# Start-up reorder: PE warm-up matmuls, later slot table, earlier shared-gate transposes, new weight-cut schedule, last expert store split over two queues

A Trainium2 kernel in raw Bass, reviewed for correctness before it was run.

## The reference

~~~python
import numpy as np
import jax
import jax.numpy as jnp
def _softmax(x, axis=-1):
    return jax.nn.softmax(x, axis=axis)
def _gelu(x):
    return jax.nn.gelu(x, approximate=True)
def _silu(x):
    return jax.nn.silu(x)
def _sigmoid(x):
    return jax.nn.sigmoid(x)
def _layernorm(x, axis=-1, eps=1e-05):
    m = jnp.mean(x, axis=axis, keepdims=True)
    v = jnp.var(x, axis=axis, keepdims=True)
    return (x - m) / jnp.sqrt(v + eps)
def _scatter_add(tgt, idx, src, axis=0):
    return tgt.at[idx].add(src)
def _segment_sum(src, seg, n):
    return jax.ops.segment_sum(src, seg, n)
kernel_name = 'mk_cond_resid_d2_seqx_r4_6b2098'
def setup_inputs(seed: int=0):
    np.random.seed(seed)
    _w = jnp.asarray
    def _rec_inputs():
        import jax
        import jax.numpy as jnp
        _rk = jax.random.key(seed)
        x = -0.0003929 + 0.9999 * jax.random.normal(jax.random.fold_in(_rk, 1), (128, 64, 256), jnp.float32)
        _lenS = 64 - jax.random.randint(jax.random.fold_in(_rk, 7), (128,), 0, max(1, 64 // 4) + 1, jnp.int32)
        _lenS2 = 64 - jax.random.randint(jax.random.fold_in(_rk, 8), (128,), 0, max(1, 64 // 4) + 1, jnp.int32)
        itok_B_0_2 = jax.random.randint(jax.random.fold_in(_rk, 11), (128,), 0, 3, jnp.int32)
        condB_zX = jax.random.uniform(jax.random.fold_in(_rk, 12), (128,), jnp.float32, 0.0, 0.983423)
        condB_zY = jax.random.uniform(jax.random.fold_in(_rk, 13), (128,), jnp.float32, 0.0, 0.979075)
        condB_zR = jax.random.uniform(jax.random.fold_in(_rk, 14), (128,), jnp.float32, 0.0, 0.9968)
        return (x, itok_B_0_2, condB_zX, condB_zY, condB_zR)
    x, itok_B_0_2, condB_zX, condB_zY, condB_zR = _rec_inputs()
    def _L0_cond_setup():
        import jax, jax.numpy as jnp
        import numpy as np
        B, S, D, F, E = (8, 512, 256, 1024, 5)
        def _dense(x, wi_, wo_):
            return jax.nn.relu(x @ wi_) @ wo_
        key = jax.random.key(seed)
        ks = jax.random.split(key, 9)
        sc = 0.02
        return {'hidden_states': jax.random.normal(ks[0], (B, S, D), jnp.float32), 'type_label': jax.random.randint(ks[1], (B,), 0, E, jnp.int32), 'wi': jax.random.normal(ks[2], (E, D, F), jnp.float32) * sc, 'wo': jax.random.normal(ks[3], (E, F, D), jnp.float32) * sc, 'swi': jax.random.normal(ks[4], (2, D, F), jnp.float32) * sc, 'swo': jax.random.normal(ks[5], (2, F, D), jnp.float32) * sc, 'g1': jax.random.normal(ks[6], (3 * D, D), jnp.float32) * sc, 'g2': jax.random.normal(ks[7], (D, 3), jnp.float32) * sc}
    _L0_cond_all = _L0_cond_setup()
    _L0_cond_in = {k: v for k, v in _L0_cond_all.items() if k in ('wi', 'wo', 'swi', 'swo', 'g1', 'g2')}
    del _L0_cond_all
    def _L1_cond_setup():
        import jax, jax.numpy as jnp
        import numpy as np
        key = jax.random.key(seed)
        k1, k2, k3, k4 = jax.random.split(key, 4)
        B, H, W = (64, 256, 256)
        return {'y': jax.random.uniform(k1, (B, H, W), dtype=jnp.float32), 'zX': jax.random.uniform(k2, (B, 1), dtype=jnp.float32), 'zY': jax.random.uniform(k3, (B, 1), dtype=jnp.float32), 'zR': jax.random.uniform(k4, (B, 1), dtype=jnp.float32), 'dx': 1, 'dy': 1}
    _L1_cond_all = _L1_cond_setup()
    _L1_cond_in = {k: v for k, v in _L1_cond_all.items() if k in ()}
    del _L1_cond_all
    return {'x': x, 'itok_B_0_2': itok_B_0_2, 'condB_zX': condB_zX, 'condB_zY': condB_zY, 'condB_zR': condB_zR, 'L0_cond_wi': _L0_cond_in['wi'], 'L0_cond_wo': _L0_cond_in['wo'], 'L0_cond_swi': _L0_cond_in['swi'], 'L0_cond_swo': _L0_cond_in['swo'], 'L0_cond_g1': _L0_cond_in['g1'], 'L0_cond_g2': _L0_cond_in['g2']}
def reference(x, itok_B_0_2, condB_zX, condB_zY, condB_zR, L0_cond_wi, L0_cond_wo, L0_cond_swi, L0_cond_swo, L0_cond_g1, L0_cond_g2):
    import jax
    import jax.numpy as jnp
    def _L0_cond_ref(hidden_states, type_label, wi, wo, swi, swo, g1, g2):
        import jax, jax.numpy as jnp
        import numpy as np
        B, S, D, F, E = (8, 512, 256, 1024, 5)
        def _dense(x, wi_, wo_):
            return jax.nn.relu(x @ wi_) @ wo_
        x = hidden_states
        s0 = _dense(x, swi[0], swo[0])
        s1 = _dense(x, swi[1], swo[1])
        wi_sel = wi[type_label]
        wo_sel = wo[type_label]
        h = jax.nn.relu(jnp.einsum('bsd,bdf->bsf', x, wi_sel))
        eo = jnp.einsum('bsf,bfd->bsd', h, wo_sel)
        gate_in = jnp.concatenate([eo[:, 0], s0[:, 0], s1[:, 0]], axis=-1)
        w = jax.nn.softmax(jax.nn.relu(gate_in @ g1) @ g2, axis=-1)
        w = w[:, :, None, None]
        return eo * w[:, 0] + s0 * w[:, 1] + s1 * w[:, 2]
    def _L1_cond_ref(y, zX, zY, zR, dx, dy):
        import jax, jax.numpy as jnp
        import numpy as np
        yp_x = jnp.pad(y, ((0, 0), (0, 0), (1, 1)), mode='reflect')
        lap_x = (yp_x[:, :, :-2] - 2.0 * y + yp_x[:, :, 2:]) / (dx * dx)
        yp_y = jnp.pad(y, ((0, 0), (1, 1), (0, 0)), mode='reflect')
        lap_y = (yp_y[:, :-2, :] - 2.0 * y + yp_y[:, 2:, :]) / (dy * dy)
        du_dt = zX[:, :, None] * lap_x + zY[:, :, None] * lap_y + zR[:, :, None] * y * (1.0 - y)
        return du_dt
    x = x + _L0_cond_ref(x, itok_B_0_2, L0_cond_wi, L0_cond_wo, L0_cond_swi, L0_cond_swo, L0_cond_g1, L0_cond_g2)
    x = x + _L1_cond_ref(x, condB_zX[:, None], condB_zY[:, None], condB_zR[:, None], 1, 1)
    return x
_drawn_inputs = setup_inputs
def setup_inputs(seed=0):
    import zlib
    import numpy as np
    out = dict(_drawn_inputs(seed))
    spreads = {}
    factors = {'L0_cond_g1': 8.0, 'L0_cond_g2': 8.0}
    for name, (base, spread) in spreads.items():
        noise = np.random.default_rng([zlib.crc32(name.encode()), seed]).standard_normal(out[name].shape)
        drawn = base * np.exp(spread * noise) if base else spread * noise
        out[name] = jnp.asarray(drawn.astype(out[name].dtype))
    for name, factor in factors.items():
        out[name] = (out[name] * factor).astype(out[name].dtype)
    return out
~~~

## The kernel before

This version passed the check below.

Parts that the change does not touch are left out, as marked.

~~~python
from contextlib import ExitStack
import concourse.bass as bass
from concourse import mybir
F32 = mybir.dt.float32
F32R = mybir.dt.float32r
I32 = mybir.dt.int32
ALU = mybir.AluOpType
ACT = mybir.ActivationFunctionType
AX_X = mybir.AxisListType.X
NS, S, D, F, E = 128, 64, 256, 1024, 5
NC = F // 128
NBIG, NSMALL, NTINY = 13, 5, 4
NU = NBIG + NSMALL + NTINY
NSLOT = 8 * NBIG + 4 * NSMALL + 2 * NTINY
UNIT_ORDER = "BBTBBSBTBSBBTBSBSBTBSB"
UNIT_SIZE = {"B": 8, "S": 4, "T": 2}
SLOT_BASE = {"B": 0, "S": 8 * NBIG, "T": 8 * NBIG + 4 * NSMALL}
UNITS = [(SLOT_BASE[_k] + UNIT_SIZE[_k] * UNIT_ORDER[:_i].count(_k), UNIT_SIZE[_k]) for _i, _k in enumerate(UNIT_ORDER)]
NT = NS // 8
HRING = 3
NH = 4
LAG = 2
ROWS_AT = 3
LAST_ORDER = (0, 3, 1, 2)
PRE, EXP, SH = "pre", "exp", "sh"
PASSES = ([(PRE, i) for i in range(2)] + [(EXP, u) for u in range(NU)] +
          [(SH, 2 * t + b) for t in range(NT) for b in range(2)])
FIRST = 2 + NU
NP = len(PASSES)
CHUNKS = [(n, c) for n in range(NP) for c in range(NC)]
G = len(CHUNKS)
def width(n):
    kind, i = PASSES[n]
    return 128 if kind == PRE else 512 if kind == SH else S * UNITS[i][1]
def blocks(n):
    return width(n) // 128
def tile_of(n):
    kind, i = PASSES[n]
    return 0 if kind == PRE else 1 + i if kind == EXP else 1 + NU + i // 2
def block_order(n):
    return LAST_ORDER if n == NP - 1 else range(blocks(n))
ACC = {}
for _n in range(NP):
    for _j in block_order(_n):
        ACC[_n, _j] = len(ACC) + 1
def acc_before(n, j):
    return max([ACC[m, j] for m in range(n) if (m, j) in ACC], default=0)
def tile_parts(n, c):
    if n == 0 or n >= FIRST - 1:
        return []
    tile = tile_of(n) + 1
    big = UNITS[tile - 1][1] == 8
    if c == (4 if n == 1 else 3):
        return [(tile, 0 if big else None)]
    return [(tile, 1)] if c == (5 if n == 1 else 6) and big else []
T_ORDER = ["counts"]
for _n, _c in CHUNKS:
    if (_n, _c) == (0, ROWS_AT):
        T_ORDER.append("rows")
    T_ORDER += tile_parts(_n, _c)
    if (_n, _c) == (2, 6):
        T_ORDER.append("gate s")
    if (_n, _c) == (FIRST, 6):
        T_ORDER.append("gate e")
    if (_n, _c) == (FIRST, 7):
        T_ORDER.append("hidden")
    if (_n, _c) == (FIRST + 1, 0):
        T_ORDER.append("logits")
    if (_n, _c) == (FIRST + 1, 1):
        T_ORDER.append("spread")
T_AT = {key: i + 1 for i, key in enumerate(T_ORDER)}
XT_ORDER = [key for key in T_ORDER if isinstance(key, tuple)]
XT_AT = {key: i + 1 for i, key in enumerate(XT_ORDER)}
def next_tile(n, c):
    if c != 4 or n < FIRST - 1 or n >= NP - 2:
        return None
    if n == FIRST - 1:
        return 0
    t, b = PASSES[n][1] // 2, PASSES[n][1] % 2
    return t + 1 if b == 1 else None
LAST_PASS = {tile_of(n): n for n in range(NP)}
def tile_last(tile):
    return (tile, 1) if (tile, 1) in T_AT else (tile, None)
FIRST_CUTS = {(0, 3): (0, 0), (0, 4): (0, 2), (0, 5): (0, 1), (0, 6): (0, 3), (0, 7): (1, 0), (1, 1): (1, 1), (1, 5): (2, 0),
              (1, 6): (2, 2), (2, 1): (2, 1), (2, 2): (2, 3), (2, 4): (1, 3), (2, 7): (1, 2)}
def cuts_at(n, c):
    out = [FIRST_CUTS[n, c]] if (n, c) in FIRST_CUTS else []
    at = {2: 0, 4: 2} if 2 <= n < 1 + NU and UNITS[n - 2][1] == 2 else {2: 0, 4: 2, 5: 1, 7: 3}
    if 2 <= n < 1 + NU and c in at:
        out.append((n + 1, at[c]))
    if 3 <= n <= 1 + NU and UNITS[n - 3][1] == 2 and c < 2:
        out.append((n, 1 + 2 * c))
    return out
def low_parts_at(n, c):
    if n < 2:
        return cuts_at(n, c)
    return cuts_at(n, c - 1) if c else cuts_at(n - 1, NC - 1) if n > 2 else []
CUT_ORDER = [k for n, c in CHUNKS for k in cuts_at(n, c)]
CUT_HI = {k: i + 1 for i, k in enumerate(CUT_ORDER)}
CUT_LO = CUT_HI
def slots_of(u):
    return UNITS[u]
class Tally:
    def __init__(self, sem):
        self.sem = sem
        self.n = 0
    def up(self, k=1):
        self.n += k
        return self.sem, k
def cond_resid_program(nc, x, itok, zx, zy, zr, wi, wo, swi, swo, g1, g2, out):
    eo_d = nc.dram_tensor("eo_scratch", (NS + NSLOT, S, D), F32, kind="Internal").ap()
    ctx = ExitStack()
    with ctx:
        def sb(name, shape, dt=F32, c=ctx):
            return c.enter_context(nc.sbuf_tensor(name, shape, dt))
        def sem(name):
            return ctx.enter_context(nc.semaphore(name))
        SWH = [sb(f"swh{i}", [128, 2, F], F32R) for i in range(2)]
        SWL = [sb(f"swl{i}", [128, 2, F], F32R) for i in range(2)]
        SWO = [sb(f"swo{i}", [128, NC, 2 * D], F32R) for i in range(2)]
        HH = sb("hh", [128, NH, 512], F32R)
        HL = sb("hl", [128, NH, 512], F32R)
        XH = [sb(f"xh{i}", [128, 1024], F32R) for i in range(2)]
        XL = [sb(f"xl{i}", [128, 1024], F32R) for i in range(2)]
        XF = sb("xf", [128, 2, 128])
        HF = sb("hf", [128, NH, 128])
        XS = [sb(f"xs{i}", [128, 4, D]) for i in range(2)]
        EO = [sb(f"eo{i}", [128, 4, D]) for i in range(2)]
        ident = sb("ident", [128, 128])
        ltri = sb("ltri", [128, 128])
        ones = sb("ones", [128, 128])
        rowi = sb("rowi", [128, NSLOT])
        b8 = sb("b8", [128, 128])
        outdef = sb("outdef", [1, NSLOT])
        pid = sb("pid", [128, 3], I32)
        pidf = sb("pidf", [128, 3])
# ... lines 137 to 144 left out
        picked = sb("picked", [128, 7])
        msel = sb("msel", [128, NSLOT])
        rowf = sb("rowf", [1, 2, NSLOT])
        tab = sb("tab", [1, 3, NSLOT], I32)
        S01 = sb("s01", [128, 2, D])
        gT = sb("gT", [128, 6, 128])
# ... lines 151 to 153 left out
        WB = sb("wb", [128, 6, NT])
        NZ = sb("nz", [128, NT])
        C2 = sb("c2", [128, NT])
        with ExitStack() as early:
            EWH = [sb(f"ewh{i}", [128, 2, F], F32R, early) for i in range(2)]
            EWL = [sb(f"ewl{i}", [128, 2, F], F32R, early) for i in range(2)]
            EWO = [sb(f"ewo{i}", [128, NC, 2 * D], F32R, early) for i in range(2)]
            RW = [sb(f"rw{i}", [128, 1024], F32, early) for i in range(4)]
        EI = [sb(f"ei{i}", [128, 4, D]) for i in range(2)]
        Y = [sb(f"y{i}", [128, 6, D]) for i in range(2)]
        SS = sb("ss", [128, 4, D])
        QQ = sb("qq", [128, 4, D])
        OT = [sb(f"ot{i}", [128, 4, D]) for i in range(2)]
# ... lines 167 to 172 left out
        hbank = [ctx.enter_context(nc.psum_tensor(f"hbank{i}", [128, 512], F32)) for i in range(HRING)]
        tbank = ctx.enter_context(nc.psum_tensor("tbank", [128, 512], F32))
        acc = [ctx.enter_context(nc.psum_tensor(f"acc{i}", [128, 512], F32)) for i in range(4)]
# ... lines 176 to 180 left out
        acc_hi = sem("acc_hi")
        acc_free = sem("acc_free")
        t_prod = sem("t_prod")
        t_hi = sem("t_hi")
# ... lines 185 to 195 left out
        x_in = [sem(f"x_in{i}") for i in range(2)]
        eo_out = [sem(f"eo_out{i}") for i in range(2)]
        dve_seq = sem("dve_seq")
        quad = sem("quad")
        gate_exp = sem("gate_exp")
        consts = sem("consts")
        lapx = sem("lapx")
        itok_in = sem("itok_in")
# ... lines 204 to 209 left out
        XB, XZ = RW[0:2], RW[2]
# ... lines 211 to 224 left out
        def raw(ws, p):
            flat = (QQ, OT[0], EO[1], EO[0])[p][:].rearrange("q j d -> q (j d)") if ws == 1 else RW[p][:]
            return flat.rearrange("q (k f) -> q k f", k=2) if p < 2 else flat.rearrange("q (c d) -> q c d", c=4)
        def cut_parts(ws, p):
# ... lines 229 to 237 left out
        def h_free(g):
            n, c = CHUNKS[g]
            if c == NC - 1:
                return acc_done, ACC[n, list(block_order(n))[-1]]
            return h_used, g + 1 - n
        def inner(t):
# ... lines 244 to 247 left out
        X_VAL = {}
        for tile in range(1 + NU + NT):
            x_slot[tile % 2] += 16 * (slots_of(tile - 1)[1] if 1 <= tile <= NU else 1)
            X_VAL[tile] = x_slot[tile % 2]
        st_slot = [0, 0]
        ST_VAL = {}
        for u in range(NU):
            st_slot[u % 2] += 16 * slots_of(u)[1]
            ST_VAL[u] = st_slot[u % 2]
        AT = {}
        block = ctx.enter_context(nc.Block())
        @block.vector
        def _(e):
            V = Tally(dve_seq)
# ... lines 262 to 264 left out
            e.memset(firsts[:, :, 0:1], 0.0).then_inc(*V.up())
            e.wait_ge(consts, 1)
            e.tensor_scalar(pid[:, 1:2], pid[:, 0:1], 7, None, ALU.bitwise_and).then_inc(*V.up())
            e.tensor_scalar(pid[:, 2:3], pid[:, 0:1], 3, None, ALU.logical_shift_right).then_inc(*V.up())
# ... lines 269 to 280 left out
            e.wait_ge(dve_seq, V.n)
            e.wait_ge(consts, 3)
            e.tensor_scalar(oneh[:], rowi[:, 0:E], cols[:, 2:3], None, ALU.is_equal).then_inc(*V.up())
            AT["oneh"] = V.n
# ... lines 285 to 288 left out
            e.wait_ge(x0_prod, 1)
            e.tensor_copy(XF[:].rearrange("p k n -> p (k n)"), acc[1][:, 0:256]).then_inc(x0_done, 1)
            e.wait_ge(t_free, T_AT["counts"])
            for a in range(3):
# ... lines 293 to 301 left out
            def first_units():
# ... lines 303 to 313 left out
                e.tensor_scalar(T(4), T(3), 4.0, None, ALU.mult).then_inc(*V.up())
                e.tensor_scalar(alone, alone, -1.0, float(NSLOT // 2 - 1), ALU.mult, ALU.add).then_inc(*V.up())
                e.wait_ge(dve_seq, V.n)
                e.tensor_scalar(base, tbl[:, 12, :], T(4), None, ALU.add).then_inc(*V.up())
# ... lines 318 to 340 left out
            def slot_table():
                e.wait_ge(t_prod, T_AT["rows"])
                e.tensor_copy(rowf[:].rearrange("p a n -> p (a n)"), tbank[0:1, 0:2 * NSLOT]).then_inc(*V.up())
                e.tensor_copy(tab[:, 2, :], tbank[0:1, 2 * NSLOT:3 * NSLOT]).then_inc(t_free, 1)
                e.wait_ge(dve_seq, V.n)
                e.tensor_copy(tab[:, 0, :], rowf[:, 0, :]).then_inc(*V.up())
                AT["samples"] = V.n
                e.wait_ge(consts, 7)
                e.scalar_tensor_tensor(rowf[:, 1, :], rowf[:, 1, :], 0.5, outdef[:],
                                       ALU.is_lt, ALU.mult).then_inc(*V.up())
                e.wait_ge(dve_seq, V.n)
                e.tensor_tensor(tab[:, 1, :], rowf[:, 0, :], rowf[:, 1, :], ALU.add).then_inc(*V.up())
                AT["targets"] = V.n
            def tile_low(tile, k):
# ... lines 355 to 363 left out
            def turn_tile(t):
                if t == 0:
                    e.wait_ge(*cut_done(1 + NU, 2))
                else:
                    e.wait_ge(xt_lo, t)
                e.wait_ge(xb_in[t % 2], 256 * (t // 2 + 1))
                e.transpose(XZ[:], XB[t % 2][:]).then_inc(xz_done, 1)
            def tile_low_whole(t):
                tile = 1 + NU + t
                e.wait_ge(xt_hi, t + 1)
                e.tensor_tensor(XL[tile % 2][:], XZ[:], XH[tile % 2][:].bitcast(F32), ALU.subtract).then_inc(xt_lo, 1)
# ... lines 375 to 423 left out
            def evacuate(n):
                kind, i = PASSES[n]
                if kind == PRE:
                    e.wait_ge(acc_done, ACC[n, 0])
                    e.tensor_copy(S01[:, i, :], acc[0][:, 0:D]).then_inc(acc_free, 1)
                    return
                for j in block_order(n):
                    e.wait_ge(acc_hi, ACC[n, j] - 2)
                    if kind == EXP:
                        dst = EO[i % 2][:, j, :]
                        e.tensor_tensor(dst, acc[j][:, D:2 * D], dst, ALU.add).then_inc(acc_free, 1)
                    else:
                        t, b = i // 2, i % 2
                        dst = EO[b][:, j, :]
                        e.scalar_tensor_tensor(dst, acc[j][:, D:2 * D], WB[:, 1 + b, t:t + 1], dst,
                                               ALU.mult, ALU.add).then_inc(acc_free, 1)
                    if n == NP - 1:
                        y = inner(NT - 1)[:, j, :]
                        e.wait_ge(acc_free, ACC[n, j])
                        e.wait_ge(dve_seq, V.n)
                        e.tensor_tensor(y, y, EO[1][:, j, :], ALU.add).then_inc(*V.up())
                        AT["last", j] = V.n
            def cut_low(ws, p):
# ... lines 447 to 449 left out
            def residual(t):
                tile = 1 + NU + t
                e.wait_ge(ei_in[t % 2], 16 * (t // 2 + 1))
                e.wait_ge(x_in[tile % 2], X_VAL[tile])
# ... lines 454 to 457 left out
            def add_shared(t, b):
                n = FIRST + 2 * t + b
                e.wait_ge(acc_free, ACC[n, 3])
                e.wait_ge(dve_seq, V.n)
                e.tensor_tensor(inner(t), inner(t), EO[b][:], ALU.add).then_inc(*V.up())
                AT["shared", t, b] = V.n
            def lap_x(t):
# ... lines 465 to 493 left out
                e.wait_ge(quad, NT - 1 + 4)
                e.tensor_tensor(QQ[:, 1:3, :], QQ[:, 1:3, :], y[:, 1:3, :], ALU.mult).then_inc(*V.up())
                e.wait_ge(lapx, 8)
                add_x(t)
                lap_y(t)
                e.wait_ge(o_out[t % 2], 16 * (t // 2))
                e.wait_ge(dve_seq, V.n)
                for a in range(2):
                    js = slice(2 * a, 2 * a + 2)
                    e.scalar_tensor_tensor(OT[t % 2][:, js, :], SS[:, js, :], WB[:, 4, t:t + 1], QQ[:, js, :],
                                           ALU.mult, ALU.add).then_inc(*V.up())
                    AT["result", t, a] = V.n
            for g in range(G + LAG):
                n, c = CHUNKS[g] if g < G else (NP, g - G)
                if (n, c) == (0, ROWS_AT):
                    slot_table()
                if g < G:
                    for tile, k in tile_parts(n, c):
                        tile_low(tile, k)
                    if next_tile(n, c) is not None:
                        turn_tile(next_tile(n, c))
                    if next_tile(n, c - 1) is not None:
                        tile_low_whole(next_tile(n, c - 1))
                if (n, c) == (2, 6):
                    e.wait_ge(t_prod, T_AT["gate s"])
                    e.tensor_copy(gT[:, 2:6, :].rearrange("p a n -> p (a n)"), tbank[:]).then_inc(t_free, 1)
                if (n, c) == (FIRST, 3):
                    gate_masks()
                if (n, c) == (FIRST, 6):
                    e.wait_ge(t_prod, T_AT["gate e"])
                    e.tensor_copy(gT[:, 0:2, :].rearrange("p a n -> p (a n)"), tbank[:, 0:256]).then_inc(t_free, 1)
                if (n, c) == (FIRST, 7):
                    e.wait_ge(t_prod, T_AT["hidden"])
                    e.tensor_scalar(z1[:].rearrange("p a n -> p (a n)"), tbank[:, 0:256], 0.0, None,
                                    ALU.max).then_inc(t_free, 1)
                if (n, c) == (FIRST + 1, 0):
                    gate_softmax()
                if (n, c) == (FIRST + 1, 1):
                    gate_spread()
                if g < G:
                    hidden_low(g)
                if (n, c) == (0, 0):
                    first_units()
                if (n, c) == (0, 1):
                    own_pair()
                if (n, c) == (0, 2):
                    own_slot()
# ... lines 541 to 544 left out
                        cut_low(ws, p)
                if FIRST <= n < NP:
                    t, b = PASSES[n][1] // 2, PASSES[n][1] % 2
                    if b == 1 and c == 2:
                        residual(t)
                    if b == 1 and c == 3:
                        add_shared(t, 0)
                    if b == 0 and t >= 1:
                        if c == 1:
                            add_shared(t - 1, 1)
                        if c == 2:
                            lap_x(t - 1)
                        if c == 3:
                            react(t - 1)
                        if c == 4:
                            add_x(t - 1)
                        if c == 5:
                            lap_y(t - 1)
                        if c == 6:
                            result(t - 1)
            last_tile(NT - 1)
        @block.tensor
        def _(e):
            e.wait_ge(consts, 4)
            e.wait_ge(dve_seq, AT["oneh"])
            e.matmul(tbank[:, 0:E], ltri[:], oneh[:], start=True, stop=True)
            e.matmul(tbank[:, E:2 * E], ones[:], oneh[:], start=True, stop=True).then_inc(t_prod, 1)
            e.wait_ge(consts, 5)
            e.wait_ge(x_in[0], X_VAL[0])
            e.transpose(acc[1][:, 0:128], XS[0][:, 0, 0:128], ident[:])
            e.transpose(acc[1][:, 128:256], XS[0][:, 0, 128:256], ident[:]).then_inc(x0_prod, 1)
            def slot_rows():
                e.wait_ge(t_free, T_AT["rows"] - 1)
                e.wait_ge(dve_seq, AT["msel"])
                for a in range(2):
                    e.matmul(tbank[0:1, a * NSLOT:(a + 1) * NSLOT], cols[:, a:a + 1], msel[:], start=True, stop=True)
                e.matmul(tbank[0:1, 2 * NSLOT:3 * NSLOT], cols[:, 2:3], msel[:], start=True,
                         stop=True).then_inc(t_prod, 1)
            def transposes(tile, k):
                src = XS[tile % 2]
                e.wait_ge(t_free, T_AT[tile, k] - 1)
                e.wait_ge(x_in[tile % 2], X_VAL[tile])
                if k is None:
                    js = UNITS[tile - 1][1] // 2
                    for kk in range(2):
                        for j in range(js):
                            at = (kk * js + j) * 128
# ... lines 592 to 605 left out
            def first_product(g):
# ... lines 607 to 611 left out
                if PASSES[n][0] == PRE:
# ... lines 613 to 617 left out
                    cs = slice(c % 4 * 128, (c % 4 + 1) * 128)
                    e.matmul(bank[:, 0:128], rw[:, 0, cs], XF[:, 0, :], start=True, stop=False)
                    e.matmul(bank[:, 0:128], rw[:, 1, cs], XF[:, 1, :], start=False, stop=True).then_inc(h_prod, 1)
                    return
                wh, wl, _ = weights(n)
# ... lines 623 to 640 left out
            def second_product(g):
# ... lines 642 to 644 left out
                if PASSES[n][0] == PRE:
                    if c == 0 and n > 0:
                        e.wait_ge(acc_free, acc_before(n, 0))
                    if c % 4 == 0:
                        e.wait_ge(w_in[n][2 + c // 4], 16)
                    e.matmul(acc[0][:, 0:D], HF[:, g % NH, :], raw(n, 2 + c // 4)[:, c % 4, :],
                             start=(c == 0), stop=last).then_inc(acc_done if last else h_used, 1)
                    return
                woc = weights(n)[2]
                if c % 4 == 0:
                    e.wait_ge(*cut_done(weight_set(n), 2 + c // 4))
                order = list(block_order(n))
                for j in order:
                    js = slice(j * 128, (j + 1) * 128)
                    if c == 0 and acc_before(n, j):
                        e.wait_ge(acc_free, acc_before(n, j))
                    e.matmul(acc[j][:, 0:2 * D], HH[:, g % NH, js], woc[:, c, :], start=(c == 0), stop=False)
                    m = e.matmul(acc[j][:, D:2 * D], HL[:, g % NH, js], woc[:, c, 0:D], start=False, stop=last)
                    if last:
                        m.then_inc(acc_done, 1)
                    elif j == order[-1]:
                        m.then_inc(h_used, 1)
            for g in range(G + LAG):
                n, c = CHUNKS[g] if g < G else (NP, g - G)
                if (n, c) == (0, ROWS_AT):
                    slot_rows()
                if g < G:
                    for tile, k in tile_parts(n, c):
                        transposes(tile, k)
                if (n, c) == (2, 6):
                    e.wait_ge(t_free, T_AT["gate s"] - 1)
                    e.wait_ge(acc_free, ACC[1, 0])
                    for a in range(2):
                        for k in range(2):
                            i = e.transpose(tbank[:, (2 * a + k) * 128:(2 * a + k + 1) * 128],
                                            S01[:, a, k * 128:(k + 1) * 128], ident[:])
                    i.then_inc(t_prod, 1)
                if (n, c) == (FIRST, 6):
                    e.wait_ge(t_free, T_AT["gate e"] - 1)
                    e.wait_ge(e0_in, 16)
                    e.transpose(tbank[:, 0:128], E0[:, 0:128], ident[:])
                    e.transpose(tbank[:, 128:256], E0[:, 128:256], ident[:]).then_inc(t_prod, 1)
                if (n, c) == (FIRST, 7):
                    gate_hidden()
                if (n, c) == (FIRST + 1, 0):
                    e.wait_ge(t_free, T_AT["logits"] - 1)
                    e.matmul(tbank[:, 0:3], z1[:, 0, :], g2s[:, 0, :], start=True, stop=False)
                    e.matmul(tbank[:, 0:3], z1[:, 1, :], g2s[:, 1, :], start=False, stop=True).then_inc(t_prod, 1)
                if (n, c) == (FIRST + 1, 1):
                    e.wait_ge(t_free, T_AT["spread"] - 1)
                    e.wait_ge(dve_seq, AT["gates"])
                    e.matmul(tbank[:, 0:6 * NT], selb[:], wx[:].rearrange("p a t -> p (a t)"), start=True,
                             stop=True).then_inc(t_prod, 1)
                if g < G:
                    first_product(g)
# ... lines 700 to 702 left out
        def _(e):
# ... lines 704 to 716 left out
            def tile_high_whole(t):
                tile = 1 + NU + t
                e.wait_ge(xz_done, t + 1)
                e.wait_ge(h_prod, (LAST_PASS[tile - 2] + 1) * NC)
# ... lines 721 to 728 left out
            def evacuate(n):
                kind, i = PASSES[n]
                for j in block_order(n):
                    if kind == EXP:
                        if j == 0 and i < 2:
                            e.wait_ge(*cut_done(1, 3 - i))
                        if j == 0 and i >= 2:
                            e.wait_ge(eo_out[i % 2], ST_VAL[i - 2])
                        e.wait_ge(acc_done, ACC[n, j])
                        e.activation(EO[i % 2][:, j, :], acc[j][:, 0:D], ACT.Copy).then_inc(acc_hi, 1)
                        continue
                    t, b = i // 2, i % 2
                    if j == 0 and t == 0:
                        e.wait_ge(eo_out[b], ST_VAL[NU - 1 if (NU - 1) % 2 == b else NU - 2])
                        e.wait_ge(t_free, T_AT["spread"])
                    if j == 0 and t >= 1:
                        e.wait_ge(dve_seq, AT["shared", t - 1, b])
                    e.wait_ge(acc_done, ACC[n, j])
                    e.activation(EO[b][:, j, :], acc[j][:, 0:D], ACT.Copy,
                                 scale=WB[:, 1 + b, t:t + 1]).then_inc(acc_hi, 1)
            def cut_high(ws, p):
                if ws < 2:
                    e.wait_ge(w_in[ws][p], 16)
                else:
                    e.wait_ge(u_in[p], 16 * (ws - 1))
                    if ws >= 4:
                        e.wait_ge(acc_done, ACC[ws - 2, blocks(ws - 2) - 1])
                e.activation(cut_parts(ws, p)[0], raw(ws, p), ACT.Copy).then_inc(w_hi, 1)
            def first_samples():
                e.wait_ge(t_free, T_AT["rows"])
                e.wait_ge(dve_seq, AT["samples"])
                for b in range(1, 8, 2):
                    e.reg_load(regs[b // 2], tab[0:1, 0, b:b + 1])
                    v = e.snap(regs[b // 2], min_val=0, max_val=NS - 1)
                    e.dma_start(XS[1][b:128:8, :, :], x[bass.ds(v, 1), :, :].rearrange("a (p j) d -> (a p) j d", p=16)) \
                        .then_inc(x_in[1], 16)
            def quadratic(t):
# ... lines 766 to 799 left out
        def _(e):
            reg = e.alloc_register("expert")
            e.iota(pid[:, 0:1], [[1, 1]], base=0, channel_multiplier=1).then_inc(consts, 1)
            e.memset(ones[:], 1.0).then_inc(consts, 1)
            e.iota(rowi[:], [[1, NSLOT]], base=0, channel_multiplier=0,
                   allow_small_or_imprecise_dtypes=True).then_inc(consts, 1)
            e.wait_ge(consts, 3)
            e.affine_select(out=ltri[:], in_=ones[:], compare_op=ALU.is_ge, fill=0.0, base=-1,
                            pattern=[[1, 128]], channel_multiplier=-1).then_inc(consts, 1)
            e.affine_select(out=ident[:], in_=ones[:], compare_op=ALU.is_equal, fill=0.0, base=0,
                            pattern=[[-1, 128]], channel_multiplier=1).then_inc(consts, 1)
            e.iota(b8[:], [[1, 8], [0, 16]], base=0, channel_multiplier=0,
                   allow_small_or_imprecise_dtypes=True).then_inc(consts, 1)
            e.iota(outdef[:], [[1, NSLOT]], base=NS, channel_multiplier=0,
                   allow_small_or_imprecise_dtypes=True).then_inc(consts, 1)
            def load_unit(u, pieces):
                ws = 2 + u
                e.reg_load(reg, tab[0:1, 2, slots_of(u)[0]:slots_of(u)[0] + 1])
                v = e.snap(reg, min_val=0, max_val=E - 1)
                a = wi[bass.ds(v, 1), :, :].rearrange("a (k p) f -> p (a k) f", p=128)
                b = wo[bass.ds(v, 1), :, :].rearrange("a (c p) d -> p (a c) d", p=128)
                for p in pieces:
                    e.wait_ge(*cut_done(0 if ws == 2 else ws - 1, p))
                    if ws == 2:
                        if p:
                            e.wait_ge(x_in[1], X_VAL[1])
                        g = 3 if p in (0, 2) else 7
                        if p < 2:
                            e.wait_ge(h_prod, g + 1)
                        else:
                            e.wait_ge(*h_free(g))
                    e.dma_start(raw(ws, p), piece_src(a, b, p)).then_inc(u_in[p], 16)
            e.wait_ge(t_free, T_AT["rows"])
            e.wait_ge(dve_seq, AT["samples"])
            load_unit(0, (0, 2, 1))
            load_unit(0, (3,))
            for u in range(1, NU):
                load_unit(u, (0, 2, 1, 3))
            t = NT - 1
            for j in LAST_ORDER:
                y = inner(t)[:, j, :]
                e.wait_ge(dve_seq, AT["last", j])
                e.wait_ge(dve_seq, AT["result", t - 1])
                e.tensor_tensor(SS[:, j, 1:D - 1], y[:, 0:D - 2], y[:, 2:D], ALU.add).then_inc(lapx, 1)
                e.tensor_tensor(SS[:, j, 0:D:D - 1], y[:, 1:D:D - 3], y[:, 1:D:D - 3], ALU.add).then_inc(lapx, 1)
        @block.sync
        def _(e):
            regs = [e.alloc_register(f"sample{k}") for k in range(4)]
            def table_value(row, slot, k, hi):
                e.reg_load(regs[k], tab[0:1, row, slot:slot + 1])
                return e.snap(regs[k], min_val=0, max_val=hi)
            def load_unit_x(u, part=None):
                tile = 1 + u
                s0, k = slots_of(u)
                if tile == 2:
                    e.wait_ge(x0_prod, 1)
                    e.wait_ge(x_in[1], X_VAL[1])
                if tile >= 3:
                    e.wait_ge(t_prod, T_AT[tile_last(tile - 2)])
                for b in part or range(k):
                    v = table_value(0, s0 + b, b % 4, NS - 1)
                    e.dma_start(XS[tile % 2][b:128:k, 0:k // 2, :],
                                x[bass.ds(v, 1), :, :].rearrange("a (p j) d -> (a p) j d", p=128 // k)) \
                        .then_inc(x_in[tile % 2], 16)
            def store_unit(u):
                s0, k = slots_of(u)
                n = 2 + u
                e.wait_ge(acc_free, ACC[n, blocks(n) - 1])
                for b in range(k):
                    v = table_value(1, s0 + b, b % 4, NS + NSLOT - 1)
                    e.dma_start(eo_d[bass.ds(v, 1), :, :].rearrange("a (p j) d -> (a p) j d", p=128 // k),
                                EO[u % 2][b:128:k, 0:k // 2, :]).then_inc(eo_out[u % 2], 16)
            def load_tile_x(t):
                tile = 1 + NU + t
                if t < 2:
                    e.wait_ge(t_prod, T_AT[tile_last(tile - 2)])
                else:
                    e.wait_ge(dve_seq, AT["residual", t - 2])
                e.dma_start(XS[tile % 2][:].rearrange("p j d -> p (j d)"), out_rows(x, t)).then_inc(x_in[tile % 2], 16)
            def load_tile_blocks(t):
                if t == 0:
                    e.wait_ge(*cut_done(1 + NU, 0))
                if t == 1:
                    e.wait_ge(*cut_done(1 + NU, 1))
                if t >= 2:
                    e.wait_ge(xz_done, t - 1)
                to = XB[t % 2][:].rearrange("p (j n) -> p j n", n=128)
                for q in range(4):
                    rows = x[8 * t + 2 * q:8 * t + 2 * q + 2, :, :].rearrange("b (m j) (k d) -> (b m) (j k) d", j=4, k=2)
                    for a in range(4):
                        e.dma_start(to[32 * a:32 * a + 32, :, 32 * q:32 * q + 32],
                                    rows[:, :, 32 * a:32 * a + 32]).then_inc(xb_in[t % 2], 16)
            def load_tile_eo(t):
                if t >= 2:
                    e.wait_ge(dve_seq, AT["residual", t - 2])
                e.dma_start(EI[t % 2][:].rearrange("p j d -> p (j d)"), out_rows(eo_d, t)).then_inc(ei_in[t % 2], 16)
            def shifted(t):
                y = Y[t % 2]
# ... lines 898 to 908 left out
            e.dma_start(XS[0][:, 0, :], x[:, 0, :]).then_inc(x_in[0], 16)
            for i in range(2):
                for p in (0, 2, 1, 3):
                    src = piece_src(swi[i].rearrange("(k p) f -> p k f", p=128),
                                    swo[i].rearrange("(c p) d -> p c d", p=128), p)
                    e.dma_start(raw(i, p), src).then_inc(w_in[i][p], 16)
            e.wait_ge(t_free, T_AT["rows"])
            e.wait_ge(dve_seq, AT["samples"])
            load_unit_x(0, range(0, 8, 2))
            load_unit_x(1)
            for a, z in enumerate((zx, zy, zr)):
                e.dma_start(vals[:, 3 + a:4 + a], col(z)).then_inc(z_in, 16)
            e.dma_start(g2s[:], g2.rearrange("(k p) d -> p k d", p=128)).then_inc(g_in, 16)
            e.wait_ge(dve_seq, AT["targets"])
            for u in range(NU):
                if u + 2 < NU:
                    load_unit_x(u + 2)
                elif u + 2 == NU:
                    load_tile_x(0)
                if u == NU - 1:
                    load_tile_blocks(0)
                if u >= 1:
                    store_unit(u - 1)
            store_unit(NU - 1)
            e.wait_ge(eo_out[0], ST_VAL[NU - 1 if NU % 2 else NU - 2])
            e.wait_ge(eo_out[1], ST_VAL[NU - 2 if NU % 2 else NU - 1])
            e.dma_start(E0[:], eo_d[0:NS, 0, :]).then_inc(e0_in, 16)
            e.dma_start(g1s[:], g1.rearrange("(k p) d -> p k d", p=128)).then_inc(g_in, 16)
            load_tile_eo(0)
            load_tile_x(1)
            load_tile_blocks(1)
            load_tile_eo(1)
            for t in range(1, NT):
                halos(t - 1)
                reflected(t - 1)
                if t + 1 < NT:
                    load_tile_blocks(t + 1)
                    load_tile_x(t + 1)
                    load_tile_eo(t + 1)
                e.wait_ge(dve_seq, AT["result", t - 1])
                e.dma_start(out_rows(out, t - 1),
                            OT[(t - 1) % 2][:].rearrange("p j d -> p (j d)")).then_inc(o_out[(t - 1) % 2], 16)
            t = NT - 1
            e.wait_ge(dve_seq, AT["last", 3])
            shifted(t)
            e.wait_ge(dve_seq, AT["last", 1])
            e.wait_ge(dve_seq, AT["last", 2])
# ... lines 956 to 962 left out
_INS = ["x", "itok_B_0_2", "condB_zX", "condB_zY", "condB_zR", "L0_cond_wi", "L0_cond_wo", "L0_cond_swi",
        "L0_cond_swo", "L0_cond_g1", "L0_cond_g2"]
def kernel(**inputs):
# ... lines 966 to 970 left out
    for name in _INS:
        a = np.ascontiguousarray(inputs[name])
        arrays[f"in_{name}"] = a
        args.append(nc.dram_tensor(f"in_{name}", a.shape, mybir.dt.from_np(a.dtype), kind="ExternalInput").ap())
    args.append(nc.dram_tensor("out_0", (NS, S, D), F32, kind="ExternalOutput").ap())
# ... lines 976 to 979 left out
~~~

## The change

The change shortens the start of the kernel and the handover from expert passes to shared passes. Fourteen throwaway matmuls on `ones` warm the PE clock while the constants are still being built. The slot table moves one chunk later, the first two pieces of the first expert unit's weights are cut ahead of the second shared set, and the gate transposes of the shared rows move from chunk (2, 6) to (2, 1). The last unit's eight stores to `eo_d` are shared between the sync and GpSimd queues.

~~~diff
--- before.py
+++ after.py
@@ -19,9 +19,10 @@
 NT = NS // 8
 HRING = 3
 NH = 4
 LAG = 2
-ROWS_AT = 3
+ROWS_AT = 4
+WARM = 14
 LAST_ORDER = (0, 3, 1, 2)
 PRE, EXP, SH = "pre", "exp", "sh"
 PASSES = ([(PRE, i) for i in range(2)] + [(EXP, u) for u in range(NU)] +
           [(SH, 2 * t + b) for t in range(NT) for b in range(2)])
@@ -57,9 +58,9 @@
 for _n, _c in CHUNKS:
     if (_n, _c) == (0, ROWS_AT):
         T_ORDER.append("rows")
     T_ORDER += tile_parts(_n, _c)
-    if (_n, _c) == (2, 6):
+    if (_n, _c) == (2, 1):
         T_ORDER.append("gate s")
     if (_n, _c) == (FIRST, 6):
         T_ORDER.append("gate e")
     if (_n, _c) == (FIRST, 7):
@@ -80,12 +81,12 @@
     return t + 1 if b == 1 else None
 LAST_PASS = {tile_of(n): n for n in range(NP)}
 def tile_last(tile):
     return (tile, 1) if (tile, 1) in T_AT else (tile, None)
-FIRST_CUTS = {(0, 3): (0, 0), (0, 4): (0, 2), (0, 5): (0, 1), (0, 6): (0, 3), (0, 7): (1, 0), (1, 1): (1, 1), (1, 5): (2, 0),
-              (1, 6): (2, 2), (2, 1): (2, 1), (2, 2): (2, 3), (2, 4): (1, 3), (2, 7): (1, 2)}
+FIRST_CUTS = {(0, 4): [(0, 0)], (0, 5): [(0, 2)], (0, 6): [(0, 1)], (0, 7): [(0, 3)], (1, 3): [(2, 0)], (1, 6): [(2, 2)],
+              (2, 0): [(1, 0)], (2, 1): [(1, 1), (2, 1)], (2, 2): [(2, 3)], (2, 4): [(1, 3)], (2, 7): [(1, 2)]}
 def cuts_at(n, c):
-    out = [FIRST_CUTS[n, c]] if (n, c) in FIRST_CUTS else []
+    out = list(FIRST_CUTS.get((n, c), ()))
     at = {2: 0, 4: 2} if 2 <= n < 1 + NU and UNITS[n - 2][1] == 2 else {2: 0, 4: 2, 5: 1, 7: 3}
     if 2 <= n < 1 + NU and c in at:
         out.append((n + 1, at[c]))
     if 3 <= n <= 1 + NU and UNITS[n - 3][1] == 2 and c < 2:
@@ -513,9 +514,9 @@
                     if next_tile(n, c) is not None:
                         turn_tile(next_tile(n, c))
                     if next_tile(n, c - 1) is not None:
                         tile_low_whole(next_tile(n, c - 1))
-                if (n, c) == (2, 6):
+                if (n, c) == (2, 1):
                     e.wait_ge(t_prod, T_AT["gate s"])
                     e.tensor_copy(gT[:, 2:6, :].rearrange("p a n -> p (a n)"), tbank[:]).then_inc(t_free, 1)
                 if (n, c) == (FIRST, 3):
                     gate_masks()
@@ -564,8 +565,11 @@
                             result(t - 1)
             last_tile(NT - 1)
         @block.tensor
         def _(e):
+            e.wait_ge(consts, 2)
+            for _ in range(WARM):
+                e.matmul(acc[3][:, 0:128], ones[:], ones[:], start=True, stop=True)
             e.wait_ge(consts, 4)
             e.wait_ge(dve_seq, AT["oneh"])
             e.matmul(tbank[:, 0:E], ltri[:], oneh[:], start=True, stop=True)
             e.matmul(tbank[:, E:2 * E], ones[:], oneh[:], start=True, stop=True).then_inc(t_prod, 1)
@@ -670,9 +674,9 @@
                     slot_rows()
                 if g < G:
                     for tile, k in tile_parts(n, c):
                         transposes(tile, k)
-                if (n, c) == (2, 6):
+                if (n, c) == (2, 1):
                     e.wait_ge(t_free, T_AT["gate s"] - 1)
                     e.wait_ge(acc_free, ACC[1, 0])
                     for a in range(2):
                         for k in range(2):
@@ -834,8 +838,16 @@
             load_unit(0, (0, 2, 1))
             load_unit(0, (3,))
             for u in range(1, NU):
                 load_unit(u, (0, 2, 1, 3))
+            u = NU - 1
+            s0, k = slots_of(u)
+            e.wait_ge(acc_free, ACC[2 + u, blocks(2 + u) - 1])
+            for b in range(1, k, 2):
+                e.reg_load(reg, tab[0:1, 1, s0 + b:s0 + b + 1])
+                v = e.snap(reg, min_val=0, max_val=NS + NSLOT - 1)
+                e.dma_start(eo_d[bass.ds(v, 1), :, :].rearrange("a (p j) d -> (a p) j d", p=128 // k),
+                            EO[u % 2][b:128:k, 0:k // 2, :]).then_inc(eo_out[u % 2], 16)
             t = NT - 1
             for j in LAST_ORDER:
                 y = inner(t)[:, j, :]
                 e.wait_ge(dve_seq, AT["last", j])
@@ -860,13 +872,13 @@
                     v = table_value(0, s0 + b, b % 4, NS - 1)
                     e.dma_start(XS[tile % 2][b:128:k, 0:k // 2, :],
                                 x[bass.ds(v, 1), :, :].rearrange("a (p j) d -> (a p) j d", p=128 // k)) \
                         .then_inc(x_in[tile % 2], 16)
-            def store_unit(u):
+            def store_unit(u, part=None):
                 s0, k = slots_of(u)
                 n = 2 + u
                 e.wait_ge(acc_free, ACC[n, blocks(n) - 1])
-                for b in range(k):
+                for b in part or range(k):
                     v = table_value(1, s0 + b, b % 4, NS + NSLOT - 1)
                     e.dma_start(eo_d[bass.ds(v, 1), :, :].rearrange("a (p j) d -> (a p) j d", p=128 // k),
                                 EO[u % 2][b:128:k, 0:k // 2, :]).then_inc(eo_out[u % 2], 16)
             def load_tile_x(t):
@@ -928,9 +940,9 @@
                 if u == NU - 1:
                     load_tile_blocks(0)
                 if u >= 1:
                     store_unit(u - 1)
-            store_unit(NU - 1)
+            store_unit(NU - 1, range(0, slots_of(NU - 1)[1], 2))
             e.wait_ge(eo_out[0], ST_VAL[NU - 1 if NU % 2 else NU - 2])
             e.wait_ge(eo_out[1], ST_VAL[NU - 2 if NU % 2 else NU - 1])
             e.dma_start(E0[:], eo_d[0:NS, 0, :]).then_inc(e0_in, 16)
             e.dma_start(g1s[:], g1.rearrange("(k p) d -> p k d", p=128)).then_inc(g_in, 16)
~~~

## The check

The check is the build for the chip, then a run in the instruction-level simulator with its race detector on. The run must end, and the outputs must be finite and agree with the reference within bounds. The ways it can end:

A. it passes
B. a data race: two accesses to the same memory (SBUF, PSUM or DRAM) that nothing orders, a PSUM bank conflict among them
C. a semaphore race: a wait that different increments can meet, or an increment or clear that is not ordered with a wait and can change what the wait sees
D. deadlock or hang: instructions wait on each other for ever, whether the build finds the cycle, the simulator stops, or the run times out
E. NaN or inf turns up in an output or on the way
F. wrong values: finite, but they differ from the reference by more than the check allows
G. a read of memory that was never written or still holds another tile's data, or an access out of bounds
H. the build refuses the kernel: no space, an operand or instruction that the hardware rules do not allow, or a check of the builder such as low-precision accumulation
I. the chip stops the program with an error

## The review, before the run

**Gate transposes at (2, 1): least trust.** In TensorE's loop the block for `(n, c) == (2, 1)` runs `e.wait_ge(acc_free, ACC[1, 0])` before `first_product(g)`. The lagged second product comes after that.

- `ACC[0, 0] = 1` and `ACC[1, 0] = 2`, since both PRE passes have one block. The wait needs `acc_free >= 2`.
- The only visible increments of `acc_free` are in the Vector `evacuate`. The second one is `evacuate(1)`, which first waits `e.wait_ge(acc_done, ACC[n, 0])`, that is `acc_done >= 2`.
- `acc_done` reaches 2 only on the last matmul of `second_product` for chunk (1, 7), g = 15.
- The loop runs `range(G + LAG)` with `LAG = 2`, so that product is issued in iteration g = 17. The call sits in the three left-out lines after `first_product(g)`; nothing earlier in the loop calls it.
- Chunk g = 17 is (2, 1), the iteration whose top now holds the wait.

TensorE therefore waits for an evacuation that needs a matmul TensorE has not yet issued. At the old place, (2, 6), g = 22, that product was five iterations past.

Vector closes a second cycle. At (2, 1) it waits `t_prod >= T_AT["gate s"]` near the top of the iteration. `evacuate(1)` appears to sit in the left-out lines 541 to 544, just before `cut_low`, in the same iteration. Even with TensorE's wait removed, its transposes would then read `S01[:, 1, :]` before it is written. (2, 2) is the earliest chunk that could work.

**T_ORDER bookkeeping.** "gate s" now falls between (1, 1) and (2, 0). Both engines visit it in that order and all values come from `T_AT`. The counting is consistent, so it does not lift the cycle.

**Warm-up matmuls.** They need only `ones`, covered by `consts >= 2`. They write `acc[3]`, which nobody reads before pass 2 opens it with `start=True`. The early x transposes use `acc[1]`. Safe.

**ROWS_AT = 4.** No tile parts exist for n = 0, so "rows" keeps its index after "counts". `AT["msel"]` is produced by (0, 2). Safe.

**FIRST_CUTS.** `cuts_at` now copies a list, and each (ws, p) key still occurs once.
- Pass 2 needs (2, 0) at its first chunk; it is cut at (1, 3).
- It needs (2, 1) at (2, 4); it is cut at (2, 1).
- It needs (2, 2) at loop position (2, 2); it is cut at (1, 6).
- It needs (2, 3) at loop position (2, 6); it is cut at (2, 2).
- `low_parts_at(2, 0)` is empty, and no cuts stand at (1, 7), so none is lost.
- EO[0] and EO[1] still wait for cuts (1, 3) and (1, 2).
- GpSimd's reloads follow `cut_done(0, p)` and the `h_prod` or `h_free` waits.

Safe.

**Split store of unit 21.**
- Unit 21 is big: sync stores b = 0, 2, 4, 6 and GpSimd stores 1, 3, 5, 7. The total on `eo_out[1]` is still 128.
- Sync waits for the full `ST_VAL` before reading `E0`, and ScalarE does before rewriting EO[1]. The earlier wait on `ST_VAL[19]` precedes unit 21's evacuation, so these increments cannot meet it.
- GpSimd waits `acc_free` for ACC[23, 3] before reading EO[1].
- It never waits `AT["targets"]` itself. Sync does, before the tile loads that feed `x_in`, TensorE, Vector and then that `acc_free`, so `tab[:, 1, :]` is ordered.
- Target rows are distinct, because unused slots go to NS + slot.
- The register bounds cover `NS + NSLOT - 1`.

**Numerics, shapes, space.** Dtypes and allocations are unchanged. The new DMA has the shape sync already used.

The program should stop at g = 17, before any output is written.

A 4%, B 2%, C 1%, D 90%, E 0.5%, F 0.5%, G 1%, H 1%, I 0%.
Forecast: D.

## The result

The version deadlocked.

~~~text
DeadlockException: Deadlock detected!
simulate(): machine quiescent with 60 timeline(s) still parked — deadlock:
  core 0 I-12542: parked on SemWait { wait: SyncWait { sync_type: semaphore, id: 107, ant_name: Some("t_prod"), wait_mode: sem_ge_imm, wait_value: Some(7), wait_reg: None }, receive_overhead_ns: 0 }
  core 0 I-15046: parked on SemWait { wait: SyncWait { sync_type: semaphore, id: 125, ant_name: Some("w_lo"), wait_mode: sem_ge_imm, wait_value: Some(9), wait_reg: None }, receive_overhead_ns: 8 }
  core 0 I-198: parked on SemWait { wait: SyncWait { sync_type: semaphore, id: 107, ant_name: Some("t_prod"), wait_mode: sem_ge_imm, wait_value: Some(5), wait_reg: None }, receive_overhead_ns: 7 }
  core 0 I-200: parked on DeviceAcquire { device: Engine { engine: DVE, component: WAIT_STAGE }, role: OTHER, parts: DeviceParts { mask: 65535, mode: 0 } }
  core 0 I-202: parked on DeviceAcquire { device: Engine { engine: DVE, component: WAIT_STAGE }, role: OTHER, parts: DeviceParts { mask: 65535, mode: 0 } }
  core 0 I-204: parked on DeviceAcquire { device: Engine { engine: DVE, component: WAIT_STAGE }, role: OTHER, parts: DeviceParts { mask: 65535, mode: 0 } }
  core 0 I-206: parked on DeviceAcquire { device: Engine { engine: DVE, component: WAIT_STAGE }, role: OTHER, parts: DeviceParts { mask: 65535, mode: 0 } }
  core 0 I-208: parked on DeviceAcquire { device: Engine { engine: DVE, component: WAIT_STAGE }, role: OTHER, parts: DeviceParts { mask: 65535, mode: 0 } }
  core 0 I-210: parked on DeviceAcquire { device: Engine { engine: DVE, component: WAIT_STAGE }, role: OTHER, parts: DeviceParts { mask: 65535, mode: 0 } }
  core 0 I-212: parked on DeviceAcquire { device: Engine { engine: DVE, component: WAIT_STAGE }, role: OTHER, parts: DeviceParts { mask: 65535, mode: 0 } }
  core 0 I-214: parked on DeviceAcquire { device: Engine { engine: DVE, component: WAIT_STAGE }, role: OTHER, parts: DeviceParts { mask: 65535, mode: 0 } }
  core 0 I-222: parked on DeviceAcquire { device: Engine { engine: DVE, component: ISSUE_QUEUE }, role: OTHER, parts: DeviceParts { mask: 65535, mode: 0 } }
  core 0 I-2344: parked on DeviceAcquire { device: Engine { engine: PE, component: WAIT_STAGE }, role: OTHER, parts: DeviceParts { mask: 65535, mode: 0 } }
  core 0 I-2344: parked on SemWait { wait: SyncWait { sync_type: semaphore, id: 106, ant_name: Some("acc_free"), wait_mode: sem_ge_imm, wait_value: Some(2), wait_reg: None }, receive_overhead_ns: 29 }
  core 0 I-2345: parked on DeviceAcquire { device: Engine { engi
~~~

## The repair

A later version passed the same check. Against the failing version:

~~~diff
--- before.py
+++ after.py
@@ -53,19 +53,19 @@
     big = UNITS[tile - 1][1] == 8
     if c == (4 if n == 1 else 3):
         return [(tile, 0 if big else None)]
     return [(tile, 1)] if c == (5 if n == 1 else 6) and big else []
 T_ORDER = ["counts"]
 for _n, _c in CHUNKS:
     if (_n, _c) == (0, ROWS_AT):
         T_ORDER.append("rows")
     T_ORDER += tile_parts(_n, _c)
-    if (_n, _c) == (2, 1):
+    if (_n, _c) == (2, 2):
         T_ORDER.append("gate s")
     if (_n, _c) == (FIRST, 6):
         T_ORDER.append("gate e")
     if (_n, _c) == (FIRST, 7):
         T_ORDER.append("hidden")
     if (_n, _c) == (FIRST + 1, 0):
         T_ORDER.append("logits")
     if (_n, _c) == (FIRST + 1, 1):
         T_ORDER.append("spread")
@@ -190,18 +190,19 @@
         u_in = [sem(f"u_in{p}") for p in range(4)]
         w_hi = sem("w_hi")
         w_lo = sem("w_lo")
         xb_in = [sem(f"xb_in{i}") for i in range(2)]
         xz_done = sem("xz_done")
         xt_hi = sem("xt_hi")
         xt_lo = sem("xt_lo")
         x_in = [sem(f"x_in{i}") for i in range(2)]
         eo_out = [sem(f"eo_out{i}") for i in range(2)]
+        last_out = sem("last_out")
         dve_seq = sem("dve_seq")
         quad = sem("quad")
         gate_exp = sem("gate_exp")
         consts = sem("consts")
         lapx = sem("lapx")
         itok_in = sem("itok_in")
         z_in = sem("z_in")
         g_in = sem("g_in")
         e0_in = sem("e0_in")
@@ -247,19 +248,19 @@
             return a[8 * t:8 * t + 8, :, :].rearrange("b (p j) d -> (b p) (j d)", j=4)
         x_slot = [0, 0]
         X_VAL = {}
         for tile in range(1 + NU + NT):
             x_slot[tile % 2] += 16 * (slots_of(tile - 1)[1] if 1 <= tile <= NU else 1)
             X_VAL[tile] = x_slot[tile % 2]
         st_slot = [0, 0]
         ST_VAL = {}
         for u in range(NU):
-            st_slot[u % 2] += 16 * slots_of(u)[1]
+            st_slot[u % 2] += 16 * slots_of(u)[1] // (2 if u == NU - 1 else 1)
             ST_VAL[u] = st_slot[u % 2]
         AT = {}
         block = ctx.enter_context(nc.Block())
         @block.vector
         def _(e):
             V = Tally(dve_seq)
             def T(i):
                 return tmp[:, i:i + 1]
             e.memset(cols[:, 1:2], 1.0).then_inc(*V.up())
@@ -440,18 +441,20 @@
                                                ALU.mult, ALU.add).then_inc(acc_free, 1)
                     if n == NP - 1:
                         y = inner(NT - 1)[:, j, :]
                         e.wait_ge(acc_free, ACC[n, j])
                         e.wait_ge(dve_seq, V.n)
                         e.tensor_tensor(y, y, EO[1][:, j, :], ALU.add).then_inc(*V.up())
                         AT["last", j] = V.n
             def cut_low(ws, p):
                 hi, lo = cut_parts(ws, p)
+                if (ws, p) == (3, 0):
+                    e.wait_ge(*cut_done(1, 1))
                 e.wait_ge(w_hi, CUT_HI[ws, p])
                 e.tensor_tensor(lo, raw(ws, p), hi.bitcast(F32), ALU.subtract).then_inc(w_lo, 1)
             def residual(t):
                 tile = 1 + NU + t
                 e.wait_ge(ei_in[t % 2], 16 * (t // 2 + 1))
                 e.wait_ge(x_in[tile % 2], X_VAL[tile])
                 e.wait_ge(dve_seq, V.n)
                 e.scalar_tensor_tensor(inner(t), EI[t % 2][:], WB[:, 0, t:t + 1], XS[tile % 2][:],
                                        ALU.mult, ALU.add).then_inc(*V.up())
@@ -509,19 +512,19 @@
                 if (n, c) == (0, ROWS_AT):
                     slot_table()
                 if g < G:
                     for tile, k in tile_parts(n, c):
                         tile_low(tile, k)
                     if next_tile(n, c) is not None:
                         turn_tile(next_tile(n, c))
                     if next_tile(n, c - 1) is not None:
                         tile_low_whole(next_tile(n, c - 1))
-                if (n, c) == (2, 1):
+                if (n, c) == (2, 2):
                     e.wait_ge(t_prod, T_AT["gate s"])
                     e.tensor_copy(gT[:, 2:6, :].rearrange("p a n -> p (a n)"), tbank[:]).then_inc(t_free, 1)
                 if (n, c) == (FIRST, 3):
                     gate_masks()
                 if (n, c) == (FIRST, 6):
                     e.wait_ge(t_prod, T_AT["gate e"])
                     e.tensor_copy(gT[:, 0:2, :].rearrange("p a n -> p (a n)"), tbank[:, 0:256]).then_inc(t_free, 1)
                 if (n, c) == (FIRST, 7):
                     e.wait_ge(t_prod, T_AT["hidden"])
@@ -669,19 +672,19 @@
                     elif j == order[-1]:
                         m.then_inc(h_used, 1)
             for g in range(G + LAG):
                 n, c = CHUNKS[g] if g < G else (NP, g - G)
                 if (n, c) == (0, ROWS_AT):
                     slot_rows()
                 if g < G:
                     for tile, k in tile_parts(n, c):
                         transposes(tile, k)
-                if (n, c) == (2, 1):
+                if (n, c) == (2, 2):
                     e.wait_ge(t_free, T_AT["gate s"] - 1)
                     e.wait_ge(acc_free, ACC[1, 0])
                     for a in range(2):
                         for k in range(2):
                             i = e.transpose(tbank[:, (2 * a + k) * 128:(2 * a + k + 1) * 128],
                                             S01[:, a, k * 128:(k + 1) * 128], ident[:])
                     i.then_inc(t_prod, 1)
                 if (n, c) == (FIRST, 6):
                     e.wait_ge(t_free, T_AT["gate e"] - 1)
@@ -738,18 +741,19 @@
                             e.wait_ge(*cut_done(1, 3 - i))
                         if j == 0 and i >= 2:
                             e.wait_ge(eo_out[i % 2], ST_VAL[i - 2])
                         e.wait_ge(acc_done, ACC[n, j])
                         e.activation(EO[i % 2][:, j, :], acc[j][:, 0:D], ACT.Copy).then_inc(acc_hi, 1)
                         continue
                     t, b = i // 2, i % 2
                     if j == 0 and t == 0:
                         e.wait_ge(eo_out[b], ST_VAL[NU - 1 if (NU - 1) % 2 == b else NU - 2])
+                        e.wait_ge(last_out, 8 * slots_of(NU - 1)[1])
                         e.wait_ge(t_free, T_AT["spread"])
                     if j == 0 and t >= 1:
                         e.wait_ge(dve_seq, AT["shared", t - 1, b])
                     e.wait_ge(acc_done, ACC[n, j])
                     e.activation(EO[b][:, j, :], acc[j][:, 0:D], ACT.Copy,
                                  scale=WB[:, 1 + b, t:t + 1]).then_inc(acc_hi, 1)
             def cut_high(ws, p):
                 if ws < 2:
                     e.wait_ge(w_in[ws][p], 16)
@@ -840,19 +844,19 @@
             for u in range(1, NU):
                 load_unit(u, (0, 2, 1, 3))
             u = NU - 1
             s0, k = slots_of(u)
             e.wait_ge(acc_free, ACC[2 + u, blocks(2 + u) - 1])
             for b in range(1, k, 2):
                 e.reg_load(reg, tab[0:1, 1, s0 + b:s0 + b + 1])
                 v = e.snap(reg, min_val=0, max_val=NS + NSLOT - 1)
                 e.dma_start(eo_d[bass.ds(v, 1), :, :].rearrange("a (p j) d -> (a p) j d", p=128 // k),
-                            EO[u % 2][b:128:k, 0:k // 2, :]).then_inc(eo_out[u % 2], 16)
+                            EO[u % 2][b:128:k, 0:k // 2, :]).then_inc(last_out, 16)
             t = NT - 1
             for j in LAST_ORDER:
                 y = inner(t)[:, j, :]
                 e.wait_ge(dve_seq, AT["last", j])
                 e.wait_ge(dve_seq, AT["result", t - 1])
                 e.tensor_tensor(SS[:, j, 1:D - 1], y[:, 0:D - 2], y[:, 2:D], ALU.add).then_inc(lapx, 1)
                 e.tensor_tensor(SS[:, j, 0:D:D - 1], y[:, 1:D:D - 3], y[:, 1:D:D - 3], ALU.add).then_inc(lapx, 1)
         @block.sync
         def _(e):
@@ -938,18 +942,19 @@
                 elif u + 2 == NU:
                     load_tile_x(0)
                 if u == NU - 1:
                     load_tile_blocks(0)
                 if u >= 1:
                     store_unit(u - 1)
             store_unit(NU - 1, range(0, slots_of(NU - 1)[1], 2))
             e.wait_ge(eo_out[0], ST_VAL[NU - 1 if NU % 2 else NU - 2])
             e.wait_ge(eo_out[1], ST_VAL[NU - 2 if NU % 2 else NU - 1])
+            e.wait_ge(last_out, 8 * slots_of(NU - 1)[1])
             e.dma_start(E0[:], eo_d[0:NS, 0, :]).then_inc(e0_in, 16)
             e.dma_start(g1s[:], g1.rearrange("(k p) d -> p k d", p=128)).then_inc(g_in, 16)
             load_tile_eo(0)
             load_tile_x(1)
             load_tile_blocks(1)
             load_tile_eo(1)
             for t in range(1, NT):
                 halos(t - 1)
                 reflected(t - 1)
~~~

## Which parts matter

Each of these was run through the same check:

- the repair without its part at lines 62 to 62 (from `if (_n, _c) == (2, 1):`) of the failing version: passed the check
- the repair without its part at lines 747 to 747 (from `e.wait_ge(t_free, T_AT["spread"])`) of the failing version: passed the check
- only the part of the repair at lines 518 to 678 (from `if (n, c) == (2, 1):`) of the failing version: failed with a data race ("RaceCondition: Single-core race (core 0) / WRITE(ewl1) without proper synchronization with prior op READ(ot0) which is DVE instruction #79, but this WRITE is only synchronized with DVE instructions through #77. / Prior Instruction I-208 : DVE TensorTensor wait:S[w_hi]>=8 out=[dt.float32r@swl1_set+512:[[2048, 128], [1024, 2], [1, 512]]] in=[dt.float32@ot0_set:[[1024, 128], [1, 1024]], dt.float32@swh1_set+512:[[2048, 128], [1024, 2], [1, 512]]] op=AluOpType.subtract  update:S[w_lo]++1")
- the repair without its part at lines 449 to 449 (from `e.wait_ge(w_hi, CUT_HI[ws, p])`) of the failing version: failed with a data race ("RaceCondition: Single-core race (core 0) / WRITE(ewl1) without proper synchronization with prior op READ(ot0) which is DVE instruction #79, but this WRITE is only synchronized with DVE instructions through #77. / Prior Instruction I-208 : DVE TensorTensor wait:S[w_hi]>=8 out=[dt.float32r@swl1_set+512:[[2048, 128], [1024, 2], [1, 512]]] in=[dt.float32@ot0_set:[[1024, 128], [1, 1024]], dt.float32@swh1_set+512:[[2048, 128], [1024, 2], [1, 512]]] op=AluOpType.subtract  update:S[w_lo]++1")
- only the part of the repair at lines 62 to 62 (from `if (_n, _c) == (2, 1):`) of the failing version: deadlocked, as before
- only the part of the repair at lines 199 to 256 (from `dve_seq = sem("dve_seq")`) of the failing version: deadlocked, as before

## Why

**The fault.** The gate transposes moved from chunk (2, 6) to (2, 1), ahead of the matmul they depend on.

Code order on TensorE comes first. `LAG = 2`, so the second product of chunk (1, 7), g = 15, is issued in iteration g = 17. Chunk g = 17 is (2, 1). The block `if (n, c) == (2, 1):` with `e.wait_ge(acc_free, ACC[1, 0])` stands before `first_product(g)`, and the second product comes after that. So the waiter stands earlier in the queue than the matmul it needs.

`ACC[1, 0]` is 2. The second increment of `acc_free` comes from Vector's `evacuate(1)`, which starts with `e.wait_ge(acc_done, ACC[n, 0])`. `acc_done` reaches 2 only when TensorE ends the g = 15 product. TensorE therefore waits for work queued behind its own wait. The tool shows it: I-2344 on `acc_free`, `wait_value: Some(2)`.

Vector blocks as well. `T_ORDER` runs counts 1, rows 2, tile 1's two parts 3 and 4, gate s 5. I-198, with `t_prod` at `Some(5)`, is Vector's gate copy. `evacuate(1)` is in left-out lines. It must lie behind that copy, since `acc_free` never reached 2. It must also lie ahead of the (2, 2) position, since the repair passes. So it belongs to the same iteration.

The other named waits fit. `t_prod` at 7 is tile 2's last part, awaited by a sync load. `w_lo` at 9 is the low cut of (2, 1), which Vector runs in iteration (2, 2).

**What cures it.** The repair moves both the Vector copy and the TensorE block to (2, 2). By then the g = 15 product is issued and `evacuate(1)` is ahead of the copy. This is a cure of the order. That part alone removed the deadlock. By the code both halves are needed; moving one alone was not run.

**A second fault behind it.** That same run then failed with `WRITE(ewl1)` against `READ(ot0)`.

- The prior operation waits `w_hi` at 8, which is cut (1, 1). `raw(1, 1)` is `OT[0]`, and the report shows those bytes shared with `ewl1`.
- The new `FIRST_CUTS` puts cut (1, 1) at chunk (2, 1), so its low cut runs in Vector's iteration (2, 2).
- The low cut of (3, 0) follows in (2, 3), synchronised only through instruction #77 while the read is #79.
- In the version before the change cut (1, 1) was at chunk (1, 1).

The repair's `e.wait_ge(*cut_done(1, 1))` in `cut_low` orders the two. The repair without it fails with this same race.

**What does not matter.** The `T_ORDER` edit at line 62 is not needed: the repair passes without it, because no tile part falls between (2, 1) and (2, 2). ScalarE's `last_out` wait is not needed either. Its next wait, `T_AT["spread"]`, already follows the `E0` load, which sync issues after its own `last_out` wait.

**Not settled.** The declaration of `last_out` and the halved `ST_VAL`, alone, still deadlock. No run shows a version with the deadlock and the race cured but `eo_out[1]` still raised from two queues. Whether that sharing would have failed is open. The runs tie the deadlock to the move to (2, 2) and the race to the missing wait in `cut_low`; whether that pair alone passes was not run.

## On a chip

The deadlock would hang a chip: TensorE would wait on a semaphore that only its own later matmul can bring about, and the Trainium skill's "TensorE: Matmul & The Clock Gate" says matmuls stay in program order, with only weight loads pulled ahead. "Debugging Trainium Hangs" lists unsatisfiable semaphore waits among the causes of hangs. Whether the second fault, an unordered write after read between two Vector instructions, does harm on a chip is not shown.

## The review in hindsight

The review chose D and named the cause. The deciding step was the count that the g = 15 product is issued in iteration g = 17, "the iteration whose top now holds the wait". The parked waits confirm it: `acc_free` at 2 on TensorE and `t_prod` at 5 on Vector. It also inferred rightly that `evacuate(1)` sits in iteration (2, 1), and that (2, 2) was the earliest workable chunk.

There is a real flaw. The `FIRST_CUTS` section ends with "Safe." after comparing set 2's cuts with the products that need them and checking the reuse of `EO` and GpSimd's reloads. It did not check whether a later cut overwrites the staging bytes of one that now runs late. The printed code hinted at this: `raw` stages set 1's piece 1 in `OT[0]`, and `OT` is allocated after the `early` stack that holds `EWL` has closed, so the two can share bytes. The late (1, 1) cut falls one iteration before the low cut of (3, 0). By the printed shapes, if the freed space is taken up again in order, `OT[0]` lies 28 to 32 KiB into it and `EWL[1]` lay at 24 to 32 KiB. The allocator's rule is not printed and `cut_parts` is left out, so the collision itself could not be proved from the page.

It also found no fault in the split store. No run shown decides that.

## What to carry to other kernels

When a step is moved earlier in a software-pipelined loop, count the iteration in which the lagged producer of its input is issued, and check that the new wait comes after that point on the same engine's queue. Check the engine that evacuates the input too, because its own wait can stand ahead of the evacuation. When weight cuts or staging loads are rescheduled, check the reuse of shared bytes as well as the deadlines: here a deadlock hid a race between a late read of `ot0` and the next write of `ewl1`.
